# A change to a kernel

A Trainium2 kernel in Tile for eight cores. Each change is traced through the code before it is run; then its result is given, and at the end why.

## The inputs

From the reference program:

~~~python
kernel_name = 'mk_early_fusion_d1_tok_img1024_r4_0dfabd'
~~~

The reference program's inputs, by name, type and shape, before any split over the cores:

~~~text
x: bfloat16 [16, 3, 128, 128]
txt: bfloat16 [16, 77, 256]
L0_tok_ln1_g: bfloat16 [768]
L0_tok_ln1_b: bfloat16 [768]
L0_tok_W: bfloat16 [256, 768]
L0_tok_b: bfloat16 [256]
L0_tok_ln2_g: bfloat16 [256]
L0_tok_ln2_b: bfloat16 [256]
L0_attn_wq: bfloat16 [256, 256]
L0_attn_bq: bfloat16 [256]
L0_attn_wk: bfloat16 [256, 256]
L0_attn_bk: bfloat16 [256]
L0_attn_wv: bfloat16 [256, 256]
L0_attn_bv: bfloat16 [256]
L0_attn_wp: bfloat16 [256, 256]
L0_attn_bp: bfloat16 [256]
L0_ffn_W1: bfloat16 [8, 256, 512]
L0_ffn_b1: bfloat16 [8, 512]
L0_ffn_W3: bfloat16 [8, 256, 512]
L0_ffn_b3: bfloat16 [8, 512]
L0_ffn_W2: bfloat16 [8, 512, 256]
L0_ffn_b2: bfloat16 [8, 256]
L0_ffn_Wg: bfloat16 [256, 8]
L0_ffn_bg: bfloat16 [8]
L0_ffn_Wf: bfloat16 [256, 256]
L0_ffn_bf: bfloat16 [256]
~~~

## The kernel

This version passes the check below. Lines that stand in the diff are not repeated here, as marked.

~~~python
import concourse.bass as bass
import concourse.tile as tile
from concourse import mybir
from concourse.libnrt import (
    PhysicalAddress,
    get_dma_mask_from_physical,
    logical_to_physical_core_id,
)
BF = mybir.dt.bfloat16
F32 = mybir.dt.float32
AF = mybir.ActivationFunctionType
ALU = mybir.AluOpType
AX = mybir.AxisListType
NEG = -1.0e30
NI, NT = 64, 77
T = NI + NT
N2 = 2 * T
CI = (NT, T)
CT = (0, T + NI)
IW = (NT, 0)
TW = (0, NI)
def input_shard_spec():
    return {
        "x": (("core_a", "core_b", "hbm"), None, None, None),
        "txt": (("core_a", "core_b", "hbm"), None, None),
    }
def kernel(tc, ins, outs):
    nc = tc.nc
    out = outs[0]
# ... lines 30 to 69 stand in the diff
        nc.sync.dma_start(out=raw[nm][:], in_=ins["L0_attn_" + nm].rearrange("(c p) f -> p c f", p=128))
    wload("wq")
    wload("wk")
    bqk = ct("bqk", [36, 4, 32])
    nc.vector.memset(bqk[:], 0.0)
# ... lines 75 to 80 stand in the diff
    bvr = brow("bvr", ins["L0_attn_bv"], 256, nc.sync)
    wload("wp")
    bpr = brow("bpr", ins["L0_attn_bp"], 256, nc.sync)
    Wg = ct("Wg", [128, 2, 8])
    nc.sync.dma_start(out=Wg[:], in_=ins["L0_ffn_Wg"].rearrange("(c p) e -> p c e", p=128))
    bgr = brow("bgr", ins["L0_ffn_bg"], 8, nc.sync)
    b13r = ct("b13r", [64, 128])
    nc.sync.dma_start(out=b13r[0:32], in_=ins["L0_ffn_b1"].rearrange("e (m p) -> (e m) p", p=128))
    nc.sync.dma_start(out=b13r[32:64], in_=ins["L0_ffn_b3"].rearrange("e (m p) -> (e m) p", p=128))
    be2 = ct("be2", [128, 256])
    nc.gpsimd.memset(be2[:], 0.0)
    nc.sync.dma_start(out=be2[0:8], in_=ins["L0_ffn_b2"][:, :])
    bfr = brow("bfr", ins["L0_ffn_bf"], 256, nc.sync)
    W1, W3, W2 = [], [], []
    for e in range(8):
        a = ct(f"W1_{e}", [128, 2, 512])
        nc.sync.dma_start(out=a[:], in_=ins["L0_ffn_W1"][e].rearrange("(c p) h -> p c h", p=128))
        W1.append(a)
        a = ct(f"W3_{e}", [128, 2, 512])
        nc.sync.dma_start(out=a[:], in_=ins["L0_ffn_W3"][e].rearrange("(c p) h -> p c h", p=128))
        W3.append(a)
        a = ct(f"W2_{e}", [128, 4, 256])
        nc.sync.dma_start(out=a[:], in_=ins["L0_ffn_W2"][e].rearrange("(c p) h -> p c h", p=128))
# ... lines 104 to 125 stand in the diff
        nc.gpsimd.affine_select(out=M2[b * 64:(b + 1) * 64, IW[b]:IW[b] + 64],
                                in_=M2[b * 64:(b + 1) * 64, IW[b]:IW[b] + 64],
                                pattern=[[1, 64]], compare_op=ALU.is_ge, fill=NEG, base=0, channel_multiplier=-1)
        c0 = T + b * NT
        nc.gpsimd.affine_select(out=M2[:, c0:c0 + NT], in_=M2[:, c0:c0 + NT],
                                pattern=[[1, NT]], compare_op=ALU.is_ge, fill=NEG, base=0, channel_multiplier=-1)
    sel = ct("sel", [128, 8, 128])
    nc.gpsimd.memset(sel[:], 1.0)
    nc.gpsimd.affine_select(out=sel[:], in_=sel[:], pattern=[[-1, 8], [0, 128]], compare_op=ALU.is_equal,
                            fill=0.0, base=0, channel_multiplier=1)
    gT = ct("gT", [128, N2])
    nc.gpsimd.memset(gT[:], 0.0)
    wqp = ct("wqp", [128, 2, 16, 32])
    wkp = ct("wkp", [128, 2, 16, 32])
    nc.gpsimd.memset(wqp[:], 0.0)
    nc.gpsimd.memset(wkp[:], 0.0)
    nc.gpsimd.tensor_copy(out=wqp[:, :, :, 0:16], in_=raw["wq"][:].rearrange("p c (h d) -> p c h d", d=16))
    nc.gpsimd.tensor_copy(out=wkp[:, :, :, 0:16], in_=raw["wk"][:].rearrange("p c (h d) -> p c h d", d=16))
    uid = [0]
    eps = ct("eps", [128, 1], F32)
    nc.vector.memset(eps[:], 1e-5)
    def rsqrt(dst, src, rows):
        nc.scalar.activation(out=dst, in_=src, func=AF.Ln, bias=eps[0:rows])
        nc.scalar.activation(out=dst, in_=dst, func=AF.Exp, scale=-0.5)
    def ln_stats(pieces, rows, n):
        uid[0] += 1
        u = uid[0]
        k = len(pieces[0])
        st = ct(f"st{u}", [rows, n, k, 6], F32)
        mv = ct(f"mv{u}", [rows, n, 2], F32)
        for i, pl in enumerate(pieces):
            for j, ap in enumerate(pl):
                nc.vector.bn_stats(out=st[:, i, j, :], in_=ap)
            nc.vector.bn_aggr(out=mv[:, i, :], in_=st[:, i])
        rs = ct(f"rs{u}", [rows, n], F32)
        rsqrt(rs[:], mv[:, :, 1], rows)
        return mv, rs
# ... lines 163 to 168 stand in the diff
        for half in range(2):
            o_ = Wp[:, dc, :, half]
            i_ = Wv[:, dc, half]
            if half:
                nc.vector.tensor_copy(out=o_, in_=i_)
# ... lines 174 to 254 stand in the diff
        for c in range(2):
            nc.tensor.transpose(out=p[:, c, 80:208], in_=img_bf[:, c * 128:(c + 1) * 128], identity=ident[:])
            for b in range(2):
                o = 0 if b == 0 else 208
                nc.tensor.transpose(out=p[:, c, o:o + NT], in_=txt_bf[:, b, c * 128:(c + 1) * 128],
                                    identity=ident[0:NT, 0:NT])
# ... lines 261 to 346 stand in the diff
            for k in range(2):
                nc.tensor.matmul(out=p[:, k, 0:T + 2 * NT], lhsT=ident[:], rhs=M2[:], start=True, stop=False,
                                 skip_group_check=True)
            for k in range(2):
                i = hp * 2 + k
                r = slice(32 * i, 32 * i + 32)
                for b in range(2):
                    nc.tensor.matmul(out=p[b * 64:(b + 1) * 64, k, 0:T], lhsT=KT[r, g, CI[b]:CI[b] + 64],
                                     rhs=QT2[r, g, b * T:(b + 1) * T], start=False, stop=False, skip_group_check=True,
                                     tile_position=(32 * i, b * 64))
            for k in range(2):
# ... lines 358 to 414 stand in the diff
        nc.tensor.matmul(out=pp[:, 0, 0:256], lhsT=img_cols(OT, c), rhs=raw["wp"][:, c], start=(c == 0), stop=False)
    nc.tensor.matmul(out=pp[:, 0, 0:256], lhsT=e0[:], rhs=bpr[:], start=False, stop=True)
    for b in range(2):
        for c in range(2):
            nc.tensor.matmul(out=pp[0:NT, 1, b * 256:(b + 1) * 256], lhsT=OT[:, c, CT[b]:CT[b] + NT],
                             rhs=raw["wp"][:, c], start=(c == 0), stop=False)
        nc.tensor.matmul(out=pp[0:NT, 1, b * 256:(b + 1) * 256], lhsT=e0[:, 0:NT], rhs=bpr[:],
                         start=False, stop=True)
    Hi = ct("Hi", [128, 256], F32)
    Ht = ct("Ht", [NT, 2, 256], F32)
    nc.vector.tensor_tensor(out=Hi[:], in0=pp[:, 0, 0:256], in1=H0[:], op=ALU.add)
    nc.vector.tensor_tensor(out=Ht[:].rearrange("p b d -> p (b d)"), in0=pp[0:NT, 1, :],
                            in1=txt_sb[:].rearrange("p b d -> p (b d)"), op=ALU.add)
    mv4, rs4 = ln_stats([[Hi[:]]], 128, 1)
    ni_bf = ct("ni_bf", [128, 256])
    norm(ni_bf[:], Hi[:], mv4, rs4, 0)
    mv5, rs5 = ln_stats([[Ht[:, b, :]] for b in range(2)], NT, 2)
    nt_bf = ct("nt_bf", [NT, 2, 256])
    for b in range(2):
        norm(nt_bf[:, b], Ht[:, b], mv5, rs5, b)
    XT = make_T2(ni_bf, nt_bf, "XT")
    pl = ps()
    nc.vector.memset(pl[:, 0, 0:24], 0.0)
    for t in range(3):
        rows = 128 if t == 0 else NT
        o = pl[0:rows, 0, t * 8:(t + 1) * 8]
        for c in range(2):
            lt = img_cols(XT, c) if t == 0 else XT[:, c, CT[t - 1]:CT[t - 1] + NT]
            nc.tensor.matmul(out=o, lhsT=lt, rhs=Wg[:, c], start=(c == 0 and t == 0), stop=False, skip_group_check=True)
        nc.tensor.matmul(out=o, lhsT=e0[:, 0:rows], rhs=bgr[:], start=False, stop=True, skip_group_check=True)
    L = ct("L", [128, 3, 8], F32)
    nc.vector.tensor_copy(out=L[:], in_=pl[:, 0, 0:24].rearrange("p (t e) -> p t e", e=8))
    M8 = ct("M8", [128, 3, 8], F32)
    for t in range(3):
        nc.vector.max(out=M8[:, t], in_=L[:, t])
    D = ct("D", [128, 3, 8], F32)
    nc.vector.tensor_tensor(out=D[:], in0=L[:], in1=M8[:, :, 0:1].broadcast_to([128, 3, 8]), op=ALU.subtract)
    E_ = ct("E_", [128, 3, 8], F32)
    nc.scalar.activation(out=E_[:], in_=D[:], func=AF.Exp)
    warm = ct("warm", [128, 1])
    nc.scalar.activation(out=warm[:], in_=E_[:, 0, 0:1], func=AF.Silu)
    msk = ct("msk", [128, 3, 8], F32)
    nc.vector.tensor_tensor(out=msk[:], in0=L[:], in1=M8[:, :, 1:2].broadcast_to([128, 3, 8]), op=ALU.is_ge)
    sm = ct("sm", [128, 3, 1], F32)
    nc.vector.tensor_reduce(out=sm[:], in_=E_[:], axis=AX.X, op=ALU.add)
    nc.vector.reciprocal(out=sm[:], in_=sm[:])
    nc.vector.tensor_tensor(out=E_[:], in0=E_[:], in1=msk[:], op=ALU.mult)
    G = ct("G", [128, 3, 8])
    nc.vector.tensor_tensor(out=G[:], in0=E_[:], in1=sm[:].broadcast_to([128, 3, 8]), op=ALU.mult)
    pg = ps(BF)
    nc.tensor.transpose(out=pg[0:8, 0, 80:208], in_=G[:, 0], identity=ident[:])
    for b in range(2):
        o = 0 if b == 0 else 208
        nc.tensor.transpose(out=pg[0:8, 0, o:o + NT], in_=G[0:NT, 1 + b], identity=ident[0:NT, 0:NT])
    nc.vector.tensor_copy(out=gT[0:8, 0:NT], in_=pg[0:8, 0, 0:NT])
    nc.vector.tensor_copy(out=gT[0:8, NT:N2], in_=pg[0:8, 0, 80:80 + N2 - NT])
    gbc = ct("gbc", [128, 8, N2])
    def gate_bcast(ep):
        p = ps()
        for k in range(2):
            nc.tensor.matmul(out=p[:, k, 0:N2], lhsT=sel[:, ep * 2 + k], rhs=gT[:], start=True, stop=True)
        nc.scalar.copy(out=gbc[:, ep * 2:ep * 2 + 2], in_=p[:, :, 0:N2])
    mix = ps()
    for oc in range(2):
        nc.tensor.matmul(out=mix[:, oc, 0:N2], lhsT=be2[:, oc * 128:(oc + 1) * 128], rhs=gT[:], start=True, stop=False)
    def layer1(e):
        hh = wrk.tile([128, 4, N2], BF, name="hh")
        for m in range(4):
            p = ps()
            for k, w in ((0, W1), (1, W3)):
                for c in range(2):
                    nc.tensor.matmul(out=p[:, k, 0:N2], lhsT=w[e][:, c, m * 128:(m + 1) * 128], rhs=XT[:, c],
                                     start=(c == 0), stop=(c == 1))
            a = wrk.tile([128, N2], BF, name="h1s")
            nc.scalar.activation(out=a[:], in_=p[:, 0, 0:N2], func=AF.Identity, bias=b13[:, 0, e, m:m + 1])
            nc.vector.scalar_tensor_tensor(out=hh[:, m], in0=p[:, 1, 0:N2], scalar=b13[:, 1, e, m:m + 1], in1=a[:],
                                           op0=ALU.add, op1=ALU.mult)
        s = wrk.tile([128, 4, N2], BF, name="hsil")
        nc.scalar.activation(out=s[:], in_=hh[:], func=AF.Silu)
        hg = wrk.tile([128, 4, N2], BF, name="hg")
        nc.vector.tensor_tensor(out=hg[:], in0=s[:], in1=gbc[:, e:e + 1].broadcast_to([128, 4, N2]), op=ALU.mult)
        return hg
    def layer2(e, hg):
        for oc in range(2):
            for m in range(4):
                nc.tensor.matmul(out=mix[:, oc, 0:N2], lhsT=W2[e][:, m, oc * 128:(oc + 1) * 128], rhs=hg[:, m],
                                 start=False, stop=(e == 7 and m == 3))
    prev = None
    for e in range(8):
        if e % 2 == 0:
            gate_bcast(e // 2)
        hg = layer1(e)
        if prev is not None:
            layer2(e - 1, prev)
        prev = hg
    layer2(7, prev)
    mT = ct("mT", [128, 2, N2])
    nc.vector.tensor_copy(out=mT[:, 0], in_=mix[:, 0, 0:N2])
    nc.scalar.copy(out=mT[:, 1], in_=mix[:, 1, 0:N2])
    po = ps()
    for c in range(2):
        nc.tensor.matmul(out=po[:, 0, 0:256], lhsT=img_cols(mT, c), rhs=Wf[:, c], start=(c == 0), stop=False)
    nc.tensor.matmul(out=po[:, 0, 0:256], lhsT=e0[:], rhs=bfr[:], start=False, stop=True)
    for b in range(2):
        for c in range(2):
            nc.tensor.matmul(out=po[0:NT, 1, b * 256:(b + 1) * 256], lhsT=mT[:, c, CT[b]:CT[b] + NT],
                             rhs=Wf[:, c], start=(c == 0), stop=False)
        nc.tensor.matmul(out=po[0:NT, 1, b * 256:(b + 1) * 256], lhsT=e0[:, 0:NT], rhs=bfr[:],
                         start=False, stop=True)
    oi = ct("oi", [128, 256])
    ot = ct("ot", [NT, 2, 256])
# ... lines 526 to 535 stand in the diff
            rank = arm.logical % 8
            base = arm.logical - rank
            node = arm.node_id_4
            p0 = logical_to_physical_core_id(base, node, trn_type="TRN2")
            if rank == 0:
                cc.wait_entry_barrier(synchronizes=[ri_[:], rt_[:]])
                tot = 0
                for r in range(1, 8):
                    pr = logical_to_physical_core_id(base + r, node, trn_type="TRN2")
                    tot += 2 * bin(get_dma_mask_from_physical(pr, p0)).count("1")
                cc.wait_inc(sem, tot, acquire=[ri_[:], rt_[:]])
            else:
                pa = PhysicalAddress.from_phys(p0)
                mask = get_dma_mask_from_physical(arm.pa.phys, p0)
                cc.remote_dma(ri_[:, rank], oi[:], remote_sem=sem, pid=pa.pnc, routing_id=pa.rid, dma_engine_mask=mask)
                cc.remote_dma(rt_[:, rank], ot[:].rearrange("p b d -> p (b d)"), remote_sem=sem, pid=pa.pnc,
                              routing_id=pa.rid, dma_engine_mask=mask)
    for b in range(2):
        nc.sync.dma_start(out=out[b, 0:64, :], in_=oi[b * 64:(b + 1) * 64, :])
        nc.sync.dma_start(out=out[b, 64:T, :], in_=ot[:, b, :])
    ov = out.rearrange("(r b) t d -> t r b d", b=2)
    for b in range(2):
        nc.sync.dma_start(out=ov[0:64, 1:8, b], in_=ri_[b * 64:(b + 1) * 64, 1:8])
    nc.scalar.dma_start(out=ov[64:T, 1:8], in_=rt_[:, 1:8].rearrange("p r (b d) -> p r b d", b=2))
~~~

## The check

Each version is built for the chip and then run in the instruction-level simulator with its race detector on. The run must end, and the outputs must be finite and agree with the reference within bounds. A version can fail by a data race, a semaphore race, a deadlock, NaN or inf, wrong values, a read of memory that it has not written, or a refusal by the build. The simulator fills memory that was never written with NaN and refuses most reads of bytes that still belong to an earlier tile. Tile gives a tile its slot at its first write; tiles of one tag take their slots in the order in which the code first writes them, while other ready work may be reordered; a deadlock over slots is found when the kernel is built.

## Change 1, to the kernel above

~~~diff
--- before.py
+++ after.py
@@ -30,40 +30,39 @@
     with (
         tc.sbuf_pool(name="cst", bufs=1) as cst,
         tc.sbuf_pool(name="wrk", bufs=2) as wrk,
-        tc.tile_pool(name="psp", bufs=4, space=bass.MemoryType.PSUM) as psp,
     ):
-        body(tc, nc, ins, out, cst, wrk, psp)
-def body(tc, nc, ins, out, cst, wrk, psp):
+        body(tc, nc, ins, out, cst, wrk)
+def body(tc, nc, ins, out, cst, wrk):
     def ct(name, shape, dt=BF):
         return cst.tile(shape, dt, name=name)
-    def ps(dt=F32):
-        if dt == F32:
-            return psp.tile([128, 2, 512], F32, name="ps")
-        return psp.tile([128, 2, 1024], BF, name="psb", tag="ps")
     nc.scalar.preload_act_table_set("natural_log_exp_and_others")
     x = ins["x"]
     XK = ct("XK", [96, 16, 128])
     W_sb = ct("W_sb", [128, 2, 768])
     nc.scalar.dma_start(out=W_sb[:], in_=ins["L0_tok_W"].rearrange("(c p) f -> p c f", p=128))
+    gb = ct("gb", [2, 768])
+    nc.sync.dma_start(out=gb[0:1], in_=ins["L0_tok_ln1_g"].rearrange("(o n) -> o n", o=1))
+    nc.sync.dma_start(out=gb[1:2], in_=ins["L0_tok_ln1_b"].rearrange("(o n) -> o n", o=1))
+    onesf = ct("onesf", [128, 128])
+    nc.vector.memset(onesf[:], 1.0)
+    ident = ct("ident", [128, 128])
+    nc.gpsimd.affine_select(out=ident[:], in_=onesf[:], pattern=[[-1, 128]], compare_op=ALU.is_equal,
+                            fill=0.0, base=0, channel_multiplier=1)
     for half in range(2):
         for b in range(2):
             for c in range(3):
                 p0 = half * 48 + c * 16
-                eng = nc.gpsimd if half else nc.sync
+                eng = nc.sync if half == 0 else (nc.gpsimd if b == 0 else nc.scalar)
                 eng.dma_start(
                     out=XK[p0:p0 + 16, b * 8:(b + 1) * 8, 0:128 - 8 * half],
                     in_=x[b, c, :, 8 * half:128].rearrange("(hy py) w -> py hy w", py=16),
                 )
     txt_sb = ct("txt_sb", [NT, 2, 256])
-    nc.scalar.dma_start(out=txt_sb[:], in_=ins["txt"].rearrange("b t d -> t b d"))
-    gb = ct("gb", [2, 768])
-    nc.sync.dma_start(out=gb[0:1], in_=ins["L0_tok_ln1_g"].rearrange("(o n) -> o n", o=1))
-    nc.sync.dma_start(out=gb[1:2], in_=ins["L0_tok_ln1_b"].rearrange("(o n) -> o n", o=1))
+    nc.sync.dma_start(out=txt_sb[:], in_=ins["txt"].rearrange("b t d -> t b d"))
     def brow(name, src, n, eng):
         t = ct(name, [128, n])
         eng.dma_start(out=t[:], in_=src.rearrange("(o n) -> o n", o=1).broadcast_to([128, n]))
         return t
-    tokb = brow("tokb", ins["L0_tok_b"], 256, nc.sync)
     raw = {}
     def wload(nm):
         raw[nm] = ct(nm + "_raw", [128, 2, 256])
@@ -75,6 +74,7 @@
     nc.vector.memset(bqk[32:36, :, 16:17], 1.0)
     nc.sync.dma_start(out=bqk[0:4, :, 0:16], in_=ins["L0_attn_bq"].rearrange("(g i d) -> g i d", g=4, i=4))
     nc.sync.dma_start(out=bqk[32:36, :, 0:16], in_=ins["L0_attn_bk"].rearrange("(g i d) -> g i d", g=4, i=4))
+    tokb = brow("tokb", ins["L0_tok_b"], 256, nc.sync)
     g2 = brow("g2", ins["L0_tok_ln2_g"], 256, nc.sync)
     b2t = brow("b2t", ins["L0_tok_ln2_b"], 256, nc.sync)
     wload("wv")
@@ -104,22 +104,18 @@
         W2.append(a)
     Wf = ct("Wf", [128, 2, 256])
     nc.sync.dma_start(out=Wf[:], in_=ins["L0_ffn_Wf"].rearrange("(c p) f -> p c f", p=128))
-    onesf = ct("onesf", [128, 128])
-    nc.vector.memset(onesf[:], 1.0)
-    ident = ct("ident", [128, 128])
-    nc.gpsimd.affine_select(out=ident[:], in_=onesf[:], pattern=[[-1, 128]], compare_op=ALU.is_equal,
-                            fill=0.0, base=0, channel_multiplier=1)
     e0 = ct("e0", [128, 128])
     nc.gpsimd.memset(e0[:], 0.0)
     nc.gpsimd.memset(e0[0:1, :], 1.0)
-    M1 = ct("M1", [128, 64 + 2 * T])
-    nc.vector.memset(M1[:], 0.0)
-    for b in range(2):
-        nc.gpsimd.affine_select(out=M1[b * 64:(b + 1) * 64, 0:64], in_=M1[b * 64:(b + 1) * 64, 0:64],
-                                pattern=[[-1, 64]], compare_op=ALU.is_ge, fill=NEG, base=0, channel_multiplier=1)
-        c0 = 64 + b * T + TW[b]
-        nc.gpsimd.affine_select(out=M1[:, c0:c0 + NT], in_=M1[:, c0:c0 + NT],
-                                pattern=[[-1, NT]], compare_op=ALU.is_ge, fill=NEG, base=0, channel_multiplier=1)
+    M1 = ct("M1", [128, 2, 64])
+    nc.gpsimd.memset(M1[:], 0.0)
+    for b in range(2):
+        nc.gpsimd.affine_select(out=M1[b * 64:(b + 1) * 64], in_=M1[b * 64:(b + 1) * 64], pattern=[[0, 2], [-1, 64]],
+                                compare_op=ALU.is_ge, fill=NEG, base=0, channel_multiplier=1)
+    MT = ct("MT", [128, 4, NT])
+    nc.gpsimd.memset(MT[:], 0.0)
+    nc.gpsimd.affine_select(out=MT[:], in_=MT[:], pattern=[[0, 4], [-1, NT]], compare_op=ALU.is_ge, fill=NEG, base=0,
+                            channel_multiplier=1)
     M2 = ct("M2", [128, T + 2 * NT])
     nc.vector.memset(M2[:], 0.0)
     for b in range(2):
@@ -163,6 +159,31 @@
     def norm(dst, src, mv, rs, i):
         nc.vector.tensor_scalar(out=dst, in0=src, scalar1=mv[:, i, 0:1], scalar2=rs[:, i:i + 1],
                                 op0=ALU.subtract, op1=ALU.mult)
+    psa = tc.tile_pool(name="psa", bufs=8, space=bass.MemoryType.PSUM)
+    pa = psa.__enter__()
+    def b1t(dt=F32):
+        if dt == F32:
+            return pa.tile([128, 512], F32, name="pa1")
+        return pa.tile([128, 1024], BF, name="pa1b", tag="pa1")
+    zt = ct("zt", [128, 512])
+    nc.vector.memset(zt[:], 0.0)
+    pz = b1t()
+    for i in range(8):
+        nc.tensor.matmul(out=pz[:], lhsT=zt[:, 0:128], rhs=zt[:], start=True, stop=True)
+    gbp = ct("gbp", [2, 8, 2, 3, 16])
+    gbv = gb[:].rearrange("p (y h f c) -> p h f c y", y=16, h=2, f=8)
+    for half in range(2):
+        nc.vector.tensor_copy(out=gbp[:, :, half], in_=gbv[:, half])
+    pgb = b1t(BF)
+    for f in range(8):
+        nc.tensor.transpose(out=pgb[0:96, f * 2:f * 2 + 2], in_=gbp[:, f].rearrange("p h c y -> p (h c y)"),
+                            identity=ident[0:2, 0:2])
+    gbc1 = ct("gbc1", [96, 8, 2])
+    nc.vector.tensor_copy(out=gbc1[:], in_=pgb[0:96, 0:16].rearrange("p (f o) -> p f o", o=2))
+    gB = ct("gB", [96, 8, 128])
+    bB = ct("bB", [96, 8, 128])
+    nc.gpsimd.tensor_copy(out=gB[:], in_=gbc1[:, :, 0:1].broadcast_to([96, 8, 128]))
+    nc.gpsimd.tensor_copy(out=bB[:], in_=gbc1[:, :, 1:2].broadcast_to([96, 8, 128]))
     Wp = ct("Wp", [128, 2, 8, 2, 3, 16])
     Wv = W_sb[:].rearrange("p d (y h f c) -> p d h f c y", y=16, h=2, f=8)
     for dc in range(2):
@@ -174,81 +195,167 @@
             else:
                 nc.scalar.copy(out=o_, in_=i_)
     WT = ct("WT", [96, 8, 256])
-    pw = ps(BF)
-    for f in range(8):
-        for dc in range(2):
-            o = (f % 4) * 256 + dc * 128
-            nc.tensor.transpose(out=pw[0:96, f // 4, o:o + 128],
-                                in_=Wp[:, dc, f].rearrange("p h c y -> p (h c y)"), identity=ident[:])
-    nc.scalar.copy(out=WT[:, 0:4], in_=pw[0:96, 0, :].rearrange("p (f d) -> p f d", f=4))
-    nc.vector.tensor_copy(out=WT[:, 4:8], in_=pw[0:96, 1, :].rearrange("p (f d) -> p f d", f=4))
-    gbp = ct("gbp", [2, 8, 2, 3, 16])
-    gbv = gb[:].rearrange("p (y h f c) -> p h f c y", y=16, h=2, f=8)
-    for half in range(2):
-        nc.vector.tensor_copy(out=gbp[:, :, half], in_=gbv[:, half])
-    pgb = ps(BF)
-    for f in range(8):
-        nc.tensor.transpose(out=pgb[0:96, 0, f * 2:f * 2 + 2], in_=gbp[:, f].rearrange("p h c y -> p (h c y)"),
-                            identity=ident[0:2, 0:2])
-    nc.tensor.transpose(out=pgb[:, 0, 32:68], in_=bqk[:].rearrange("p i d -> p (i d)"), identity=ident[0:36, 0:36])
-    nc.tensor.transpose(out=pgb[:, 0, 128:192], in_=b13r[:], identity=ident[0:64, 0:64])
-    gbc1 = ct("gbc1", [96, 8, 2])
-    nc.vector.tensor_copy(out=gbc1[:], in_=pgb[0:96, 0, 0:16].rearrange("p (f o) -> p f o", o=2))
-    bqkc = ct("bqkc", [128, 36], F32)
-    nc.vector.tensor_copy(out=bqkc[:], in_=pgb[:, 0, 32:68])
-    b13 = ct("b13", [128, 2, 8, 4], F32)
-    nc.vector.tensor_copy(out=b13[:], in_=pgb[:, 0, 128:192].rearrange("p (a e m) -> p a e m", a=2, e=8))
-    gB = ct("gB", [96, 8, 128])
-    bB = ct("bB", [96, 8, 128])
-    nc.vector.tensor_copy(out=gB[:], in_=gbc1[:, :, 0:1].broadcast_to([96, 8, 128]))
-    nc.vector.tensor_copy(out=bB[:], in_=gbc1[:, :, 1:2].broadcast_to([96, 8, 128]))
-    mvt, rst = ln_stats([[txt_sb[:, b, :]] for b in range(2)], NT, 2)
-    xt_bf = ct("xt_bf", [NT, 2, 256])
-    for b in range(2):
-        norm(xt_bf[:, b], txt_sb[:, b], mvt, rst, b)
+    for q in range(2):
+        pw = b1t(BF)
+        for f in range(q * 4, q * 4 + 4):
+            for dc in range(2):
+                o = (f % 4) * 256 + dc * 128
+                nc.tensor.transpose(out=pw[0:96, o:o + 128], in_=Wp[:, dc, f].rearrange("p h c y -> p (h c y)"),
+                                    identity=ident[:])
+        src = pw[0:96, :].rearrange("p (f d) -> p f d", f=4)
+        if q == 0:
+            nc.scalar.copy(out=WT[:, 0:4], in_=src)
+        else:
+            nc.vector.tensor_copy(out=WT[:, 4:8], in_=src)
     xf = XK[:].rearrange("p a (w f) -> p f (a w)", f=16)[:, 0:8, :]
     XG = ct("XG", [96, 8, 128])
-    nc.vector.tensor_tensor(out=XG[:], in0=xf, in1=gB[:], op=ALU.mult)
-    XS = ct("XS", [96, 8, 128])
-    nc.scalar.activation(out=XS[:], in_=xf, func=AF.Square)
-    pe = ps()
-    pc = ps()
-    oc1 = onesf[0:96, 0:1]
+    nc.vector.tensor_tensor(out=XG[:, 0:4], in0=xf[:, 0:4], in1=gbc1[:, 0:4, 0:1].broadcast_to([96, 4, 128]), op=ALU.mult)
+    gcf = ct("gcf", [96, 8], F32)
+    nc.vector.tensor_copy(out=gcf[:], in_=gbc1[:, :, 0])
+    for f in range(4, 8):
+        nc.scalar.activation(out=XG[:, f], in_=xf[:, f], func=AF.Copy, scale=gcf[:, f:f + 1])
+    pgm = b1t()
+    psm = b1t()
+    pe = b1t()
+    pcs = b1t()
+    pcc = b1t()
     for f in range(8):
-        nc.tensor.matmul(out=pe[:, 1, 0:1], lhsT=xf[:, f], rhs=oc1, start=(f == 0), stop=(f == 7),
-                         skip_group_check=True)
+        nc.tensor.matmul(out=pcs[:, 0:256], lhsT=gB[:, f], rhs=WT[:, f], start=(f == 0), stop=(f == 7))
     for f in range(8):
-        nc.tensor.matmul(out=pe[:, 1, 1:2], lhsT=XS[:, f], rhs=oc1, start=False, stop=(f == 7), skip_group_check=True)
+        nc.tensor.matmul(out=pgm[:, 0:128], lhsT=xf[:, f], rhs=xf[:, f], start=(f == 0), stop=(f == 7))
     for f in range(8):
-        nc.tensor.matmul(out=pe[:, 0, 0:256], lhsT=XG[:, f], rhs=WT[:, f], start=(f == 0), stop=(f == 7))
+        nc.tensor.matmul(out=psm[:, 0:1], lhsT=xf[:, f], rhs=onesf[0:96, 0:1], start=(f == 0), stop=(f == 7))
     for f in range(8):
-        nc.tensor.matmul(out=pc[:, 0, 0:256], lhsT=gB[:, f], rhs=WT[:, f], start=(f == 0), stop=(f == 7))
+        nc.tensor.matmul(out=pe[:, 0:256], lhsT=XG[:, f], rhs=WT[:, f], start=(f == 0), stop=(f == 7))
     for f in range(8):
-        nc.tensor.matmul(out=pc[:, 1, 0:256], lhsT=bB[:, f], rhs=WT[:, f], start=(f == 0), stop=False)
-    nc.tensor.matmul(out=pc[:, 1, 0:256], lhsT=e0[:], rhs=tokb[:], start=False, stop=True)
-    ms = ct("ms", [128, 2], F32)
-    nc.vector.tensor_scalar(out=ms[:], in0=pe[:, 1, 0:2], scalar1=1.0 / 768, scalar2=None, op0=ALU.mult)
+        nc.tensor.matmul(out=pcc[:, 0:256], lhsT=bB[:, f], rhs=WT[:, f], start=(f == 0), stop=False)
+    nc.tensor.matmul(out=pcc[:, 0:256], lhsT=e0[:], rhs=tokb[:], start=False, stop=True)
+    sq = ct("sq", [128, 1], F32)
+    junk = ct("junk", [128, 128], F32)
+    nc.vector.scalar_tensor_tensor(out=junk[:], in0=pgm[:, 0:128], scalar=1.0 / 768, in1=ident[:], op0=ALU.mult,
+                                   op1=ALU.mult, accum_out=sq[:])
     nmu = ct("nmu", [128, 1], F32)
-    nc.vector.tensor_scalar(out=nmu[:], in0=ms[:, 0:1], scalar1=-1.0, scalar2=None, op0=ALU.mult)
+    nc.vector.tensor_scalar(out=nmu[:], in0=psm[:, 0:1], scalar1=-1.0 / 768, scalar2=None, op0=ALU.mult)
+    m2 = ct("m2", [128, 1], F32)
+    nc.vector.tensor_tensor(out=m2[:], in0=nmu[:], in1=nmu[:], op=ALU.mult)
     va = ct("va", [128, 1], F32)
-    nc.vector.scalar_tensor_tensor(out=va[:], in0=nmu[:], scalar=ms[:, 0:1], in1=ms[:, 1:2], op0=ALU.mult, op1=ALU.add)
+    nc.vector.tensor_scalar(out=va[:], in0=sq[:], scalar1=m2[:], scalar2=0.0, op0=ALU.subtract, op1=ALU.max)
     r1 = ct("r1", [128, 1], F32)
-    nc.vector.tensor_scalar(out=va[:], in0=va[:], scalar1=0.0, scalar2=None, op0=ALU.max)
     rsqrt(r1[:], va[:], 128)
     u0 = ct("u0", [128, 256], F32)
     accs = ct("accs", [128, 256], F32)
-    nc.scalar.copy(out=accs[:], in_=pe[:, 0, 0:256])
-    nc.vector.scalar_tensor_tensor(out=u0[:], in0=pc[:, 0, 0:256], scalar=nmu[:], in1=accs[:], op0=ALU.mult, op1=ALU.add)
+    nc.scalar.copy(out=accs[:], in_=pcs[:, 0:256])
+    nc.vector.scalar_tensor_tensor(out=u0[:], in0=accs[:], scalar=nmu[:], in1=pe[:, 0:256], op0=ALU.mult, op1=ALU.add)
     y0 = ct("y0", [128, 256], F32)
-    nc.vector.scalar_tensor_tensor(out=y0[:], in0=u0[:], scalar=r1[:], in1=pc[:, 1, 0:256], op0=ALU.mult, op1=ALU.add)
+    nc.vector.scalar_tensor_tensor(out=y0[:], in0=u0[:], scalar=r1[:], in1=pcc[:, 0:256], op0=ALU.mult, op1=ALU.add)
     mv2, rs2 = ln_stats([[y0[:]]], 128, 1)
+    z0 = ct("z0", [128, 256], F32)
+    nc.vector.scalar_tensor_tensor(out=z0[:], in0=y0[:], scalar=mv2[:, 0, 0:1], in1=g2[:], op0=ALU.subtract, op1=ALU.mult)
     H0 = ct("H0", [128, 256], F32)
-    norm(H0[:], y0[:], mv2, rs2, 0)
-    nc.vector.tensor_tensor(out=H0[:], in0=H0[:], in1=g2[:], op=ALU.mult)
-    nc.vector.tensor_tensor(out=H0[:], in0=H0[:], in1=b2t[:], op=ALU.add)
+    nc.vector.scalar_tensor_tensor(out=H0[:], in0=z0[:], scalar=rs2[:, 0:1], in1=b2t[:], op0=ALU.mult, op1=ALU.add)
     mv3, rs3 = ln_stats([[H0[:]]], 128, 1)
     xi_bf = ct("xi_bf", [128, 256])
     norm(xi_bf[:], H0[:], mv3, rs3, 0)
+    mvt, rst = ln_stats([[txt_sb[:, b, :]] for b in range(2)], NT, 2)
+    xt_bf = ct("xt_bf", [NT, 2, 256])
+    for b in range(2):
+        norm(xt_bf[:, b], txt_sb[:, b], mvt, rst, b)
+    pbk = b1t(BF)
+    nc.tensor.transpose(out=pbk[:, 0:36], in_=bqk[:].rearrange("p i d -> p (i d)"), identity=ident[0:36, 0:36])
+    bqkc = ct("bqkc", [128, 36], F32)
+    nc.vector.tensor_copy(out=bqkc[:], in_=pbk[:, 0:36])
+    QT = ct("QT", [128, 4, N2])
+    KT = ct("KT", [128, 4, N2])
+    Vi = ct("Vi", [128, 16, 17])
+    Vt = ct("Vt", [NT, 2, 16, 17])
+    nc.gpsimd.memset(Vi[:, :, 16:17], 1.0)
+    nc.gpsimd.memset(Vt[:, :, :, 16:17], 1.0)
+    pxt = b1t(BF)
+    for c in range(2):
+        for b in range(2):
+            o = (c * 2 + b) * 80
+            nc.tensor.transpose(out=pxt[:, o:o + NT], in_=xt_bf[:, b, c * 128:(c + 1) * 128], identity=ident[0:NT, 0:NT])
+    xTt = ct("xTt", [128, 2, 2, NT])
+    nc.vector.tensor_copy(out=xTt[:].rearrange("p c b t -> p (c b) t"),
+                          in_=pxt[:, 0:320].rearrange("p (x t) -> p x t", t=80)[:, :, 0:NT])
+    qk = ((QT, wqp, 0), (KT, wkp, 32))
+    for (dst, w, c0) in qk:
+        wv_ = w[:].rearrange("p c h d -> p c (h d)")
+        for gp in range(2):
+            p = b1t()
+            for gi in range(2):
+                g = gp * 2 + gi
+                o = p[:, gi * 154:(gi + 1) * 154]
+                for c in range(2):
+                    nc.tensor.matmul(out=o, lhsT=wv_[:, c, g * 128:(g + 1) * 128],
+                                     rhs=xTt[:, c].rearrange("p b t -> p (b t)"),
+                                     start=(c == 0), stop=(c == 1), skip_group_check=True)
+            for gi in range(2):
+                g = gp * 2 + gi
+                for b in range(2):
+                    o = p[:, gi * 154 + b * NT:gi * 154 + (b + 1) * NT]
+                    nc.scalar.activation(out=dst[:, g, CT[b]:CT[b] + NT], in_=o, func=AF.Identity,
+                                         bias=bqkc[:, c0 + g:c0 + g + 1])
+    pvt = b1t()
+    for b in range(2):
+        o = pvt[0:NT, b * 256:(b + 1) * 256]
+        for c in range(2):
+            nc.tensor.matmul(out=o, lhsT=xTt[:, c, b], rhs=raw["wv"][:, c], start=(c == 0), stop=False,
+                             skip_group_check=True)
+        nc.tensor.matmul(out=o, lhsT=e0[:, 0:NT], rhs=bvr[:], start=False, stop=True, skip_group_check=True)
+    nc.scalar.copy(out=Vt[:, :, :, 0:16], in_=pvt[0:NT, :].rearrange("p (b h d) -> p b h d", b=2, d=16))
+    m0n = ct("m0n", [NT, 2, 4, 4], F32)
+    for gp in range(2):
+        for i in range(4):
+            p = b1t()
+            r = slice(32 * i, 32 * i + 32)
+            nc.tensor.matmul(out=p[:, 0:308], lhsT=ident[:], rhs=MT[:].rearrange("p x t -> p (x t)"), start=True,
+                             stop=False, skip_group_check=True)
+            for j in range(2):
+                for b in range(2):
+                    o = (j * 2 + b) * NT
+                    cols = slice(CT[b], CT[b] + NT)
+                    nc.tensor.matmul(out=p[0:NT, o:o + NT], lhsT=QT[r, gp * 2 + j, cols], rhs=KT[r, gp * 2 + j, cols],
+                                     start=False, stop=(j == 1 and b == 1), skip_group_check=True,
+                                     tile_position=(32 * i, 0))
+            nc.vector.tensor_reduce(out=m0n[:, gp, i], in_=p[0:NT, 0:308].rearrange("p (x t) -> p x t", t=NT), axis=AX.X,
+                                    op=ALU.max, negate=True)
+    pxi = b1t(BF)
+    xTi = ct("xTi", [128, 2, 128])
+    for c in range(2):
+        nc.tensor.transpose(out=pxi[:, c * 128:(c + 1) * 128], in_=xi_bf[:, c * 128:(c + 1) * 128], identity=ident[:])
+    nc.vector.tensor_copy(out=xTi[:], in_=pxi[:, 0:256].rearrange("p (c t) -> p c t", c=2))
+    for (dst, w, c0) in qk:
+        wv_ = w[:].rearrange("p c h d -> p c (h d)")
+        p = b1t()
+        for g in range(4):
+            for c in range(2):
+                nc.tensor.matmul(out=p[:, g * 128:(g + 1) * 128], lhsT=wv_[:, c, g * 128:(g + 1) * 128], rhs=xTi[:, c],
+                                 start=(c == 0), stop=(c == 1), skip_group_check=True)
+        if c0 == 0:
+            nc.vector.tensor_tensor(out=dst[:, :, NT:NT + 128], in0=p[:].rearrange("p (g t) -> p g t", g=4),
+                                    in1=bqkc[:, 0:4].rearrange("p (g o) -> p g o", o=1).broadcast_to([128, 4, 128]),
+                                    op=ALU.add)
+        else:
+            for g in range(4):
+                nc.scalar.activation(out=dst[:, g, NT:NT + 128], in_=p[:, g * 128:(g + 1) * 128], func=AF.Identity,
+                                     bias=bqkc[:, c0 + g:c0 + g + 1])
+    pv = b1t()
+    for c in range(2):
+        nc.tensor.matmul(out=pv[:, 0:256], lhsT=xTi[:, c], rhs=raw["wv"][:, c], start=(c == 0), stop=False)
+    nc.tensor.matmul(out=pv[:, 0:256], lhsT=e0[:], rhs=bvr[:], start=False, stop=True)
+    nc.scalar.copy(out=Vi[:, :, 0:16], in_=pv[:, 0:256].rearrange("p (h d) -> p h d", d=16))
+    pb = b1t(BF)
+    nc.tensor.transpose(out=pb[:, 0:64], in_=b13r[:], identity=ident[0:64, 0:64])
+    b13 = ct("b13", [128, 2, 8, 4], F32)
+    nc.vector.tensor_copy(out=b13[:], in_=pb[:, 0:64].rearrange("p (a e m) -> p a e m", a=2, e=8))
+    psa.__exit__(None, None, None)
+    psb_ = tc.tile_pool(name="psp", bufs=4, space=bass.MemoryType.PSUM)
+    psp = psb_.__enter__()
+    def ps(dt=F32):
+        if dt == F32:
+            return psp.tile([128, 2, 512], F32, name="ps")
+        return psp.tile([128, 2, 1024], BF, name="psb", tag="ps")
     def make_T2(img_bf, txt_bf, name):
         p = ps(BF)
         r = ct(name, [128, 2, N2])
@@ -261,86 +368,66 @@
         nc.vector.tensor_copy(out=r[:, :, 0:NT], in_=p[:, :, 0:NT])
         nc.scalar.copy(out=r[:, :, NT:N2], in_=p[:, :, 80:80 + N2 - NT])
         return r
-    xT = make_T2(xi_bf, xt_bf, "xT")
-    QT = ct("QT", [128, 4, N2])
-    KT = ct("KT", [128, 4, N2])
-    for (dst, w, c0) in ((QT, wqp, 0), (KT, wkp, 32)):
-        wv_ = w[:].rearrange("p c h d -> p c (h d)")
-        for gp in range(2):
-            p = ps()
-            for gi in range(2):
-                g = gp * 2 + gi
-                for c in range(2):
-                    nc.tensor.matmul(out=p[:, gi, 0:N2], lhsT=wv_[:, c, g * 128:(g + 1) * 128], rhs=xT[:, c],
-                                     start=(c == 0), stop=(c == 1))
-                if gi == 0:
-                    nc.vector.tensor_scalar(out=dst[:, g], in0=p[:, gi, 0:N2], scalar1=bqkc[:, c0 + g:c0 + g + 1],
-                                            scalar2=None, op0=ALU.add)
-                else:
-                    nc.scalar.activation(out=dst[:, g], in_=p[:, gi, 0:N2], func=AF.Identity,
-                                         bias=bqkc[:, c0 + g:c0 + g + 1])
     def img_cols(tl, c):
         return tl[:, c, NT:NT + 128]
-    Vi = ct("Vi", [128, 16, 17])
-    Vt = ct("Vt", [NT, 2, 16, 17])
-    nc.gpsimd.memset(Vi[:, :, 16:17], 1.0)
-    nc.gpsimd.memset(Vt[:, :, :, 16:17], 1.0)
-    pv = ps()
-    for c in range(2):
-        nc.tensor.matmul(out=pv[:, 0, 0:256], lhsT=img_cols(xT, c), rhs=raw["wv"][:, c], start=(c == 0), stop=False)
-    nc.tensor.matmul(out=pv[:, 0, 0:256], lhsT=e0[:], rhs=bvr[:], start=False, stop=True)
-    for b in range(2):
-        for c in range(2):
-            nc.tensor.matmul(out=pv[0:NT, 1, b * 256:(b + 1) * 256], lhsT=xT[:, c, CT[b]:CT[b] + NT],
-                             rhs=raw["wv"][:, c], start=(c == 0), stop=False)
-        nc.tensor.matmul(out=pv[0:NT, 1, b * 256:(b + 1) * 256], lhsT=e0[:, 0:NT], rhs=bvr[:],
-                         start=False, stop=True)
-    nc.vector.tensor_copy(out=Vi[:, :, 0:16], in_=pv[:, 0, 0:256].rearrange("p (h d) -> p h d", d=16))
-    nc.scalar.copy(out=Vt[:, :, :, 0:16], in_=pv[0:NT, 1, :].rearrange("p (b h d) -> p b h d", b=2, d=16))
-    NMi = ct("NMi", [128, 16, 32])
-    NMt = ct("NMt", [NT, 2, 16, 32])
+    NMi = ct("NMi", [128, 4, 4, 32])
+    NMt = ct("NMt", [NT, 2, 4, 4, 32])
     nc.gpsimd.memset(NMi[:], 0.0)
     nc.gpsimd.memset(NMt[:], 0.0)
+    m1n = ct("m1n", [NT, 2, 4, 4], F32)
     QT2 = ct("QT2", [128, 4, N2])
     PT = ct("PT", [128, 16, T + 2 * NT])
     Oi = ct("Oi", [128, 256])
     Ot = ct("Ot", [NT, 2, 256])
-    def pass1(g):
+    def pass1(gp):
         for hp in range(2):
             p = ps()
             for k in range(2):
-                nc.tensor.matmul(out=p[:, k, 0:64 + N2], lhsT=ident[:], rhs=M1[:], start=True, stop=False,
-                                 skip_group_check=True)
-            for k in range(2):
-                i = hp * 2 + k
-                r = slice(32 * i, 32 * i + 32)
-                for b in range(2):
-                    nc.tensor.matmul(out=p[b * 64:(b + 1) * 64, k, 0:64], lhsT=QT[r, g, CI[b]:CI[b] + 64],
-                                     rhs=KT[r, g, CI[b]:CI[b] + 64], start=False, stop=False, skip_group_check=True,
-                                     tile_position=(32 * i, b * 64))
-            for k in range(2):
-                i = hp * 2 + k
-                r = slice(32 * i, 32 * i + 32)
-                for b in range(2):
-                    nc.tensor.matmul(out=p[0:NT, k, 64 + b * T:64 + (b + 1) * T], lhsT=QT[r, g, CT[b]:CT[b] + NT],
-                                     rhs=KT[r, g, b * T:(b + 1) * T], start=False, stop=(b == 1), skip_group_check=True,
-                                     tile_position=(32 * i, 0))
-            h0 = g * 4 + hp * 2
-            nc.vector.tensor_reduce(out=NMi[:, h0:h0 + 2, 16:17], in_=p[:, :, 0:64], axis=AX.X, op=ALU.max, negate=True)
+                nc.tensor.matmul(out=p[:, k, 0:128], lhsT=ident[:], rhs=M1[:].rearrange("p j t -> p (j t)"), start=True,
+                                 stop=False, skip_group_check=True)
+            for j in range(2):
+                g = gp * 2 + j
+                for k in range(2):
+                    i = hp * 2 + k
+                    r = slice(32 * i, 32 * i + 32)
+                    for b in range(2):
+                        cols = slice(CI[b], CI[b] + 64)
+                        nc.tensor.matmul(out=p[b * 64:(b + 1) * 64, k, j * 64:(j + 1) * 64], lhsT=QT[r, g, cols],
+                                         rhs=KT[r, g, cols], start=False, stop=False, skip_group_check=True,
+                                         tile_position=(32 * i, b * 64))
+            for j in range(2):
+                g = gp * 2 + j
+                for k in range(2):
+                    i = hp * 2 + k
+                    r = slice(32 * i, 32 * i + 32)
+                    for b in range(2):
+                        o = 128 + (j * 2 + b) * 64
+                        nc.tensor.matmul(out=p[0:NT, k, o:o + 64], lhsT=QT[r, g, CT[b]:CT[b] + NT],
+                                         rhs=KT[r, g, CI[b]:CI[b] + 64], start=False, stop=(j == 1 and b == 1),
+                                         skip_group_check=True, tile_position=(32 * i, 0))
             nc.vector.tensor_reduce(
-                out=NMt[:, :, h0:h0 + 2, 16].rearrange("p b h -> p h b"),
-                in_=p[0:NT, :, 64:64 + N2].rearrange("p k (b t) -> p k b t", b=2), axis=AX.X, op=ALU.max, negate=True)
-    def pass1b(g):
+                out=NMi[:, gp * 2:gp * 2 + 2, hp * 2:hp * 2 + 2, 16].rearrange("p j k -> p k j"),
+                in_=p[:, :, 0:128].rearrange("p k (j t) -> p k j t", j=2), axis=AX.X, op=ALU.max, negate=True)
+            nc.vector.tensor_reduce(
+                out=m1n[:, gp, hp * 2:hp * 2 + 2], in_=p[0:NT, :, 128:384].rearrange("p k (x t) -> p k x t", t=64),
+                axis=AX.X, op=ALU.max, negate=True)
+        for b in range(2):
+            nc.vector.tensor_tensor(
+                out=NMt[:, b, gp * 2:gp * 2 + 2, :, 16].rearrange("p j i -> p i j"),
+                in0=m0n[:, gp].rearrange("p i (j b) -> p i j b", b=2)[:, :, :, b],
+                in1=m1n[:, gp].rearrange("p i (j b) -> p i j b", b=2)[:, :, :, b], op=ALU.min)
+    def pass1b(gp):
         p = ps()
-        gs = slice(g * 4, g * 4 + 4)
-        nc.tensor.matmul(out=p[:, 0, 0:N2], lhsT=ident[:], rhs=QT[:, g], start=True, stop=False, skip_group_check=True)
-        nc.tensor.matmul(out=p[:, 0, NT:NT + 128],
-                         lhsT=NMi[:, gs].rearrange("p h d -> p (h d)"), rhs=ident[:],
-                         start=False, stop=False, skip_group_check=True)
-        for b in range(2):
-            nc.tensor.matmul(out=p[:, 0, CT[b]:CT[b] + NT], lhsT=NMt[:, b, gs].rearrange("p h d -> p (h d)"),
-                             rhs=ident[0:NT, 0:NT], start=False, stop=(b == 1), skip_group_check=True)
-        nc.scalar.copy(out=QT2[:, g], in_=p[:, 0, 0:N2])
+        for j in range(2):
+            g = gp * 2 + j
+            nc.tensor.matmul(out=p[:, j, 0:N2], lhsT=ident[:], rhs=QT[:, g], start=True, stop=False,
+                             skip_group_check=True)
+            nc.tensor.matmul(out=p[:, j, NT:NT + 128], lhsT=NMi[:, g].rearrange("p i d -> p (i d)"), rhs=ident[:],
+                             start=False, stop=False, skip_group_check=True)
+            for b in range(2):
+                nc.tensor.matmul(out=p[:, j, CT[b]:CT[b] + NT], lhsT=NMt[:, b, g].rearrange("p i d -> p (i d)"),
+                                 rhs=ident[0:NT, 0:NT], start=False, stop=(b == 1), skip_group_check=True)
+        nc.scalar.copy(out=QT2[:, gp * 2:gp * 2 + 2], in_=p[:, :, 0:N2])
     def pass2(g):
         for hp in range(2):
             p = ps()
@@ -358,57 +445,53 @@
                 i = hp * 2 + k
                 r = slice(32 * i, 32 * i + 32)
                 for b in range(2):
-                    nc.tensor.matmul(out=p[0:NT, k, T + b * NT:T + (b + 1) * NT],
-                                     lhsT=KT[r, g, CT[b]:CT[b] + NT],
-                                     rhs=QT2[r, g, CT[b]:CT[b] + NT], start=False, stop=(b == 1),
+                    cols = slice(CT[b], CT[b] + NT)
+                    nc.tensor.matmul(out=p[0:NT, k, T + b * NT:T + (b + 1) * NT], lhsT=KT[r, g, cols],
+                                     rhs=QT2[r, g, cols], start=False, stop=(b == 1),
                                      skip_group_check=True, tile_position=(32 * i, 0))
             h0 = g * 4 + hp * 2
             nc.scalar.activation(out=PT[:, h0:h0 + 2], in_=p[:, :, 0:T + 2 * NT], func=AF.Exp, scale=0.25)
-    def pv_mm(g):
+    def pv_mm(gp):
         p = ps()
-        for i in range(4):
-            h = g * 4 + i
+        pt_ = (p[0:NT, 1, 0:136], p[0:NT, 0, 256:392])
+        hs = [(i, gp * 8 + i) for i in range(8)]
+        for i, h in hs:
             for b in range(2):
                 r = slice(b * 64, (b + 1) * 64)
                 nc.tensor.matmul(out=p[r, 0, i * 17:(i + 1) * 17], lhsT=PT[r, h, IW[b]:IW[b] + 64], rhs=Vi[r, h],
-                                 start=(i == 0), stop=(i == 3), skip_group_check=True)
-        pt_ = (p[0:NT, 1, 0:68], p[0:NT, 0, 128:196])
-        for i in range(4):
-            h = g * 4 + i
+                                 start=(i == 0), stop=(i == 7), skip_group_check=True)
+        for i, h in hs:
             for b in range(2):
                 r = slice(b * 64, (b + 1) * 64)
                 nc.tensor.matmul(out=pt_[b][:, i * 17:(i + 1) * 17], lhsT=PT[r, h, TW[b]:TW[b] + NT], rhs=Vi[r, h],
                                  start=(i == 0 and b == 0), stop=False, skip_group_check=True)
-        for i in range(4):
-            h = g * 4 + i
+        for i, h in hs:
             for b in range(2):
                 nc.tensor.matmul(out=pt_[b][:, i * 17:(i + 1) * 17],
                                  lhsT=PT[0:NT, h, T + b * NT:T + (b + 1) * NT],
-                                 rhs=Vt[:, b, h], start=False, stop=(i == 3), skip_group_check=True)
-        pvw = [(p[:, 0, 0:68], 128, Oi[:, g * 64:(g + 1) * 64])]
-        pvw += [(pt_[b], NT, Ot[:, b, g * 64:(g + 1) * 64]) for b in range(2)]
+                                 rhs=Vt[:, b, h], start=False, stop=(i == 7), skip_group_check=True)
+        cs = slice(gp * 128, (gp + 1) * 128)
+        pvw = [(p[:, 0, 0:136], 128, Oi[:, cs])]
+        pvw += [(pt_[b], NT, Ot[:, b, cs]) for b in range(2)]
+        rrs = []
         for j, (src, rows, dst) in enumerate(pvw):
             v = src.rearrange("p (h d) -> p h d", d=17)
-            rr = wrk.tile([rows, 4, 1], F32, name=f"rr{j}")
+            rr = wrk.tile([rows, 8, 1], F32, name=f"rr{j}")
             nc.vector.reciprocal(out=rr[:], in_=v[:, :, 16:17])
+            rrs.append((v, rr))
+        for (v, rr), (src, rows, dst) in zip(rrs, pvw):
             nc.vector.tensor_tensor(out=dst.rearrange("p (h d) -> p h d", d=16), in0=v[:, :, 0:16],
-                                    in1=rr[:].broadcast_to([rows, 4, 16]), op=ALU.mult)
+                                    in1=rr[:].broadcast_to([rows, 8, 16]), op=ALU.mult)
     pass1(0)
+    pass1(1)
     pass1b(0)
-    pass1(1)
     pass2(0)
+    pass2(1)
     pass1b(1)
-    pass1(2)
-    pass2(1)
+    pass2(2)
     pv_mm(0)
-    pass1b(2)
-    pass1(3)
-    pass2(2)
+    pass2(3)
     pv_mm(1)
-    pass1b(3)
-    pass2(3)
-    pv_mm(2)
-    pv_mm(3)
     OT = make_T2(Oi, Ot, "OT")
     pp = ps()
     for c in range(2):
@@ -526,10 +609,9 @@
     nc.vector.tensor_tensor(out=oi[:], in0=po[:, 0, 0:256], in1=Hi[:], op=ALU.add)
     nc.vector.tensor_tensor(out=ot[:].rearrange("p b d -> p (b d)"), in0=po[0:NT, 1, :],
                             in1=Ht[:].rearrange("p b d -> p (b d)"), op=ALU.add)
+    psb_.__exit__(None, None, None)
     ri_ = ct("recv_i", [128, 8, 256])
     rt_ = ct("recv_t", [NT, 8, 512])
-    nc.gpsimd.memset(ri_[:], 0.0)
-    nc.gpsimd.memset(rt_[:], 0.0)
     with tc.collective(replica_groups=[list(range(8))], shared_outs=[ri_[:], rt_[:]], sems=1) as cc:
         sem = cc.sems[0]
         for arm in tc.SwitchCoreId([mybir.EngineType.Pool]):
~~~

### Trace

**Step 1. The diff by hunk.**
- Setup: `psp` leaves the `with`. `gb`, `onesf` and `ident` move up. The half-1 loads of `XK` split over gpsimd and scalar. `txt_sb` and `tokb` change place or queue.
- Masks: `M1` becomes [128,2,64], and `MT` [128,4,77] is new.
- Pool `psa`: tag `pa1`, 8 one-bank slots, used by tiles from `pz` to `pb`.
- Tokenizer: a Gram matrix `pgm` replaces `XS`, and `XG` is split over two engines.
- Q/K/V: text columns first, image columns later. `m0n` is new.
- `psp` opens after `psa` closes.
- pass1, pass1b and pv_mm work on pairs of groups.
- Tail: `psp` closes early, and the memsets of `ri_` and `rt_` are removed.

**Step 2. Slots of `pa1`.** First writes run `pz`, `pgb`, `pw`, `pw`, `pcs`, `pgm`, `psm`, `pe`: eight banks, 16 KiB per partition. Can the ninth, `pcc`, block? It can take the slot of `pz`, whose last accessor is the eighth warm-up matmul, earlier on PE. `pbk` can take the slot of `pgb`, read by the `gbc1` copy. The readers of `pgm`, `psm`, `pe`, `pcs` and `pcc` all precede `pbk` in the code, ending with the `y0` line. In the m0n loop, each tile is reduced in the trip that fills it. No cycle appears. `psp` then takes 4 × 2 banks after `psa.__exit__`.

**Step 3. Early operands.** `ident` is written by `affine_select` from `onesf` before any transpose. `bvr`, `e0`, `g2`, `b2t` and `raw["wv"]` are written above their first uses. `pa` is rebound in the collective arm, but `b1t` is no longer called there. XK half 1 fills columns 0:120; `xf` reaches at most 7·16+7 = 119, so no hole is read.

**Step 4. Statistics.** The diagonal of `pgm` holds the sum of squares; `in1=ident[:]` selects it and `accum_out=sq[:]` collects it, scaled by 1/768. The Skill's text does not say which reduction this accumulator applies, so a sum is the natural reading and a small risk remains. `nmu` is minus the mean, and `va = max(sq - nmu², 0)`. `u0 = accs*nmu + pe` and `y0 = u0*r1 + pcc` each take one PSUM tensor, within the VectorE limit the Trainium skill's PSUM page states. `H0 = (y0-mean)*g2*rs + b2t` is the old formula, reordered.

**Step 5. Text and image columns.** T = 141 and N2 = 282. Text fills 0:77 and 205:282, image fills 77:205. `m0n` uses only `CT` columns, written by the first qk loop. pass1 uses all 282 of `QT`, and of `KT` the image columns, after the second. `pxt` transposes start at 0, 80, 160 and 240 with 77 columns. The PSUM page says an odd 2-byte count zeroes the next half-word; that is column 77 of each block, which is not read.

**Step 6. Bits in pass1.** The identity matmul writes columns 0:128 of bank k with `start=True`, clearing the bank's bits on all quadrants. Image scores then add onto columns 0:128. Text-by-image scores go to 128 + (2j+b)·64, at 128, 192, 256 and 320, each written once with clear bits, so they overwrite. The reduce reads 128:384, exactly that range. Both row tiles i = 2hp+k sit in separate banks k. `m1n` and `m0n` share the order x = 2j+b; `ALU.min` of negated maxima gives the joint negated maximum.

**Step 7. pass1b and pv_mm.** `pass1b(0)` follows both pass1 calls and writes QT2 groups 0 and 1; `pass1b(1)` precedes `pass2(2)`. `pv_mm(0)` reads heads 0–7 after pass2(0) and pass2(1), `pv_mm(1)` heads 8–15 after pass2(3). In bank 0, i=0 clears quadrants 0–1 (b=0) and 2–3 (b=1); `pt_[1]` at 256:392 then finds clear bits. `pt_[0]` in bank 1 clears with its own start. Columns 0:136 and 256:392 do not overlap. These places hold.

**Step 8. Receive buffers.** The removed lines are `nc.gpsimd.memset(ri_[:], 0.0)` and `nc.gpsimd.memset(rt_[:], 0.0)`. Who writes `ri_[:, 1:8]` now?
- Rank 0: seven senders write `ri_[:, rank]` and `rt_[:, rank]`, and `cc.wait_inc(sem, tot, acquire=[ri_[:], rt_[:]])` waits for every engine's completion before the output loads. Slot 0 is unwritten and unread. On this core the reads are covered.
- Rank 1, rank 4 and rank 7: the `else` arm sends with `pid=pa.pnc`, computed from `p0`, the physical id of rank 0. Nothing is sent to any other core, so their own `ri_` and `rt_` receive nothing.

**Step 9. Readers on those ranks.** Are the final copies limited to rank 0? `ov[0:64, 1:8, b], in_=ri_[b * 64:(b + 1) * 64, 1:8]` and `in_=rt_[:, 1:8]...` stand at function level, after the `SwitchCoreId` block, with no branch around them. Each of the seven ranks therefore reads 7 × 512 bytes per partition of `ri_`, and 7 × 1024 of `rt_`, that no instruction or remote transfer wrote there. Before the change the memset supplied zeros. The symbolic writes in the arms may satisfy Tile's tracking, but they do not put bytes into ranks 1–7.

**Step 10. Weighing.** The riskier attention rewrite holds on the printed lines. The remaining fault does not depend on the schedule: on seven cores the last DMAs should read never-written SBUF, full of NaN, and carry it into `out`. Whether the check looks at those cores' reads and outputs is not printed; the old version left zeros there and passed, so only rank 0 may be compared for values. If the unwritten read itself is caught, that is the first failure; NaN in an output is the second form. The forecast is a read of unwritten memory, with real doubt left for a pass.

Verdict before the run: it reads memory that it has not written, or goes out of bounds (chance of passing: 39 in 100).

### Result

The version read memory that it had not written, or went out of bounds.

~~~text
concourse.bass_interp.WorkerFailure: Worker process crashed during simulation: 5 (exit code 1), 6 (exit code 1)
Worker 5 raised RuntimeError: Attempt to read data for sbuf tensor recv_i_1393 (id: 194) accessed memory that's uninitialized
(The other workers' errors are in this exception's `raised`, and on stderr.)
~~~

## Trying a fix

Steps 8 and 9 found this fault. Workers 5 and 6 crashed, and worker 5's message names `recv_i`, the tensor of `ri_`. This repair gives `ri_` and `rt_` bytes on the sending ranks before the output loads: both removed memsets return.

~~~diff
--- before.py
+++ after.py
@@ -613,4 +613,6 @@
     ri_ = ct("recv_i", [128, 8, 256])
     rt_ = ct("recv_t", [NT, 8, 512])
+    nc.gpsimd.memset(ri_[:], 0.0)
+    nc.gpsimd.memset(rt_[:], 0.0)
     with tc.collective(replica_groups=[list(range(8))], shared_outs=[ri_[:], rt_[:]], sems=1) as cc:
         sem = cc.sems[0]
~~~

Every core again writes all of `ri_` and `rt_` before the collective, as in the passing version. No tile is added, so space is unchanged. The remaining risk is a fault that the crash hid: wrong values from the rewritten statistics or attention, such as what `accum_out=sq[:]` collects. The printed lines of those places hold, which favours a pass. Chance of passing: 86 in 100.

The patched version passed the check.

The run confirms that writing both buffers cures the unwritten read, and that the rest of change 1 passes with it; the patched version was not run on a chip. It gives up the removal of the two memsets. They were restored together, so neither is tested alone. The output copies read slots 1:8, so clearing those slots alone would cover the reads too; that was not run.

## Why change 1 failed

The deciding rule, that a DMA may not read SBUF bytes that nothing has written, comes from the check. `cc.wait_inc` does not help ranks 1 to 7: it stands in rank 0's arm and only declares a count that later reads of the acquired buffers wait for. Before the change the two memsets defined every slot on every core.

On a chip ranks 1 to 7 would store leftover SBUF into their own `out`, while rank 0's copies read only delivered slots. The passing version stores zeros there and is accepted, so those rows are likely not compared, and the objection is mainly the checker's; not run on a chip.

The trace in hindsight. Steps 8 and 9 hold and decided the case. Their sizes recount correctly: 7 × 256 × 2 = 7 × 512 bytes of `ri_`, and 7 × 512 × 2 = 7 × 1024 of `rt_`, per partition. The result settles step 10's doubt whether reads on the other cores are looked at. Step 9's remark on Tile's tracking was a guess, though the program did build and reach simulation. Step 4's accumulator reading was also an assumption; the patched version, with the same lines, passed.

To carry over. When a change removes the clearing of a receive buffer, list for each rank who writes the bytes that the code after the arms reads; a buffer filled by remote sends on one rank only can stay unwritten on all the others.
